# Earlier start of the second layer norm, smaller phase-boundary waits and a re-spread weight split in a fused AdaLN gated-delta and FFN kernel

A Trainium2 kernel in raw Bass, reviewed for correctness before it was run.

## The reference

~~~python
import numpy as np
import jax
import jax.numpy as jnp
def _softmax(x, axis=-1):
    return jax.nn.softmax(x, axis=axis)
def _gelu(x):
    return jax.nn.gelu(x, approximate=True)
def _silu(x):
    return jax.nn.silu(x)
def _sigmoid(x):
    return jax.nn.sigmoid(x)
def _layernorm(x, axis=-1, eps=1e-05):
    m = jnp.mean(x, axis=axis, keepdims=True)
    v = jnp.var(x, axis=axis, keepdims=True)
    return (x - m) / jnp.sqrt(v + eps)
def _scatter_add(tgt, idx, src, axis=0):
    return tgt.at[idx].add(src)
def _segment_sum(src, seg, n):
    return jax.ops.segment_sum(src, seg, n)
kernel_name = 'mk_adaln_d1_jaxref_r4_04c994'
def setup_inputs(seed: int=0):
    np.random.seed(seed)
    _w = jnp.asarray
    def _L0_attn_setup():
        import jax, jax.numpy as jnp
        import numpy as np
        B, T, HIDDEN = (2, 1024, 512)
        NUM_HEADS, HEAD_K, HEAD_V = (6, 64, 128)
        KEY_DIM, VALUE_DIM = (NUM_HEADS * HEAD_K, NUM_HEADS * HEAD_V)
        CONV_K, CHUNK, EPS = (4, 64, 1e-05)
        def short_conv(x, w):
            K = w.shape[1]
            xp = jnp.pad(x, ((0, 0), (K - 1, 0), (0, 0)))
            y = sum((xp[:, i:i + x.shape[1], :] * w[:, i] for i in range(K)))
            return jax.nn.silu(y)
        def l2norm(x):
            return x * jax.lax.rsqrt(jnp.sum(x * x, -1, keepdims=True))
        def _step(S, xs):
            qt, kt, vt, gt, bt = xs
            S = S * jnp.exp(gt)[..., None, None]
            pred = jnp.einsum('bhk,bhkv->bhv', kt, S)
            delta = (vt - pred) * bt[..., None]
            S = S + jnp.einsum('bhk,bhv->bhkv', kt, delta)
            return (S, jnp.einsum('bhk,bhkv->bhv', qt, S))
        def _chunk(S, xs):
            return jax.lax.scan(_step, S, xs)
        _chunk_ckpt = jax.checkpoint(_chunk)
        def gated_delta_rule(q, k, v, g, beta):
            b, t, h, dk = q.shape
            dv = v.shape[-1]
            q = l2norm(q) * dk ** (-0.5)
            k = l2norm(k)
            nc = t // CHUNK
            def to_scan(x):
                x = x.reshape(b, nc, CHUNK, *x.shape[2:])
                return jnp.moveaxis(x, 0, 2)
            xs = tuple(map(to_scan, (q, k, v, g, beta)))
            S0 = jnp.zeros((b, h, dk, dv), q.dtype)
            _, o = jax.lax.scan(_chunk_ckpt, S0, xs)
            return jnp.moveaxis(o, 2, 0).reshape(b, t, h, dv)
        key = jax.random.key(seed)
        ks = jax.random.split(key, 14)
        def lin(k, fi, fo):
            return jax.random.normal(k, (fi, fo), jnp.float32) / np.sqrt(fi)
        A = jax.random.uniform(ks[11], (NUM_HEADS,), minval=0.001, maxval=16.0)
        dt = jnp.exp(jax.random.uniform(ks[12], (NUM_HEADS,)) * (np.log(0.1) - np.log(0.001)) + np.log(0.001))
        dt = jnp.clip(dt, 0.0001)
        return {'hidden_states': jax.random.normal(ks[0], (B, T, HIDDEN), jnp.float32), 'Wq': lin(ks[1], HIDDEN, KEY_DIM), 'Wk': lin(ks[2], HIDDEN, KEY_DIM), 'Wv': lin(ks[3], HIDDEN, VALUE_DIM), 'Wa': lin(ks[4], HIDDEN, NUM_HEADS), 'Wb': lin(ks[5], HIDDEN, NUM_HEADS), 'Wg': lin(ks[6], HIDDEN, VALUE_DIM), 'Wo': lin(ks[7], VALUE_DIM, HIDDEN), 'conv_wq': jax.random.normal(ks[8], (KEY_DIM, CONV_K), jnp.float32) / np.sqrt(CONV_K), 'conv_wk': jax.random.normal(ks[9], (KEY_DIM, CONV_K), jnp.float32) / np.sqrt(CONV_K), 'conv_wv': jax.random.normal(ks[10], (VALUE_DIM, CONV_K), jnp.float32) / np.sqrt(CONV_K), 'A_log': jnp.log(A), 'dt_bias': dt + jnp.log(-jnp.expm1(-dt)), 'norm_weight': jnp.ones((HEAD_V,), jnp.float32)}
    _L0_attn_in = _L0_attn_setup()
    def _L0_ffn_setup():
        import jax, jax.numpy as jnp
        import numpy as np
        DIM_IN = 512
        DIM_HIDDEN = 2048
        key = jax.random.key(seed)
        k_x, k_g, k_u, k_d = jax.random.split(key, 4)
        s_in = 1.0 / np.sqrt(DIM_IN)
        s_hid = 1.0 / np.sqrt(DIM_HIDDEN)
        x = jax.random.normal(k_x, (4, 512, DIM_IN), dtype=jnp.float32)
        w_gate = jax.random.uniform(k_g, (DIM_HIDDEN, DIM_IN), jnp.float32, -s_in, s_in)
        w_up = jax.random.uniform(k_u, (DIM_HIDDEN, DIM_IN), jnp.float32, -s_in, s_in)
        w_down = jax.random.uniform(k_d, (DIM_IN, DIM_HIDDEN), jnp.float32, -s_hid, s_hid)
        return {'x': x, 'w_gate': w_gate, 'w_up': w_up, 'w_down': w_down}
    _L0_ffn_in = _L0_ffn_setup()
    _L0_c = _w((lambda *s: np.random.randn(*s).astype(np.float32) * 0.05)(4, 512))
    _L0_wmod = _w((lambda *s: np.random.randn(*s).astype(np.float32) * 0.05)(512, 6 * 512) * 512 ** (-0.5))
    _d = {'L0_attn_hidden_states': _L0_attn_in['hidden_states'], 'L0_attn_Wq': _L0_attn_in['Wq'], 'L0_attn_Wk': _L0_attn_in['Wk'], 'L0_attn_Wv': _L0_attn_in['Wv'], 'L0_attn_Wa': _L0_attn_in['Wa'], 'L0_attn_Wb': _L0_attn_in['Wb'], 'L0_attn_Wg': _L0_attn_in['Wg'], 'L0_attn_Wo': _L0_attn_in['Wo'], 'L0_attn_conv_wq': _L0_attn_in['conv_wq'], 'L0_attn_conv_wk': _L0_attn_in['conv_wk'], 'L0_attn_conv_wv': _L0_attn_in['conv_wv'], 'L0_attn_A_log': _L0_attn_in['A_log'], 'L0_attn_dt_bias': _L0_attn_in['dt_bias'], 'L0_attn_norm_weight': _L0_attn_in['norm_weight'], 'L0_ffn_w_gate': _L0_ffn_in['w_gate'], 'L0_ffn_w_up': _L0_ffn_in['w_up'], 'L0_ffn_w_down': _L0_ffn_in['w_down'], 'L0_c': _L0_c, 'L0_wmod': _L0_wmod}
    _x0 = _d['L0_attn_hidden_states']
    _d['L0_attn_hidden_states'] = jax.random.normal(jax.random.fold_in(jax.random.key(seed), 1), (4, 512, 512), dtype=_x0.dtype)
    del _x0
    return _d
def reference(L0_attn_hidden_states, L0_attn_Wq, L0_attn_Wk, L0_attn_Wv, L0_attn_Wa, L0_attn_Wb, L0_attn_Wg, L0_attn_Wo, L0_attn_conv_wq, L0_attn_conv_wk, L0_attn_conv_wv, L0_attn_A_log, L0_attn_dt_bias, L0_attn_norm_weight, L0_ffn_w_gate, L0_ffn_w_up, L0_ffn_w_down, L0_c, L0_wmod):
    def _L0_attn_ref(hidden_states, Wq, Wk, Wv, Wa, Wb, Wg, Wo, conv_wq, conv_wk, conv_wv, A_log, dt_bias, norm_weight):
        import jax, jax.numpy as jnp
        import numpy as np
        B, T, HIDDEN = (2, 1024, 512)
        NUM_HEADS, HEAD_K, HEAD_V = (6, 64, 128)
        KEY_DIM, VALUE_DIM = (NUM_HEADS * HEAD_K, NUM_HEADS * HEAD_V)
        CONV_K, CHUNK, EPS = (4, 64, 1e-05)
        def short_conv(x, w):
            K = w.shape[1]
            xp = jnp.pad(x, ((0, 0), (K - 1, 0), (0, 0)))
            y = sum((xp[:, i:i + x.shape[1], :] * w[:, i] for i in range(K)))
            return jax.nn.silu(y)
        def l2norm(x):
            return x * jax.lax.rsqrt(jnp.sum(x * x, -1, keepdims=True))
        def _step(S, xs):
            qt, kt, vt, gt, bt = xs
            S = S * jnp.exp(gt)[..., None, None]
            pred = jnp.einsum('bhk,bhkv->bhv', kt, S)
            delta = (vt - pred) * bt[..., None]
            S = S + jnp.einsum('bhk,bhv->bhkv', kt, delta)
            return (S, jnp.einsum('bhk,bhkv->bhv', qt, S))
        def _chunk(S, xs):
            return jax.lax.scan(_step, S, xs)
        _chunk_ckpt = jax.checkpoint(_chunk)
        def gated_delta_rule(q, k, v, g, beta):
            b, t, h, dk = q.shape
            dv = v.shape[-1]
            q = l2norm(q) * dk ** (-0.5)
            k = l2norm(k)
            nc = t // CHUNK
            def to_scan(x):
                x = x.reshape(b, nc, CHUNK, *x.shape[2:])
                return jnp.moveaxis(x, 0, 2)
            xs = tuple(map(to_scan, (q, k, v, g, beta)))
            S0 = jnp.zeros((b, h, dk, dv), q.dtype)
            _, o = jax.lax.scan(_chunk_ckpt, S0, xs)
            return jnp.moveaxis(o, 2, 0).reshape(b, t, h, dv)
        b, t, _ = hidden_states.shape
        q = short_conv(hidden_states @ Wq, conv_wq).reshape(b, t, NUM_HEADS, HEAD_K)
        k = short_conv(hidden_states @ Wk, conv_wk).reshape(b, t, NUM_HEADS, HEAD_K)
        v = short_conv(hidden_states @ Wv, conv_wv).reshape(b, t, NUM_HEADS, HEAD_V)
        beta = jax.nn.sigmoid(hidden_states @ Wb)
        g = -jnp.exp(A_log) * jax.nn.softplus(hidden_states @ Wa + dt_bias)
        o = gated_delta_rule(q, k, v, g, beta)
        gate = (hidden_states @ Wg).reshape(b, t, NUM_HEADS, HEAD_V)
        o = o * jax.lax.rsqrt(jnp.mean(o * o, -1, keepdims=True) + EPS) * norm_weight
        o = o * jax.nn.silu(gate)
        return o.reshape(b, t, VALUE_DIM) @ Wo
    def _L0_ffn_ref(x, w_gate, w_up, w_down):
        import jax, jax.numpy as jnp
        import numpy as np
        DIM_IN = 512
        DIM_HIDDEN = 2048
        gate = jnp.einsum('bsd,hd->bsh', x, w_gate)
        up = jnp.einsum('bsd,hd->bsh', x, w_up)
        gated = jax.nn.silu(gate) * up
        return jnp.einsum('bsh,dh->bsd', gated, w_down)
    x = L0_attn_hidden_states
    mod = (_silu(L0_c) @ L0_wmod).reshape(L0_c.shape[0], 6, 1, -1)
    sa, ca, ga, sb, cb, gb = (mod[:, 0], mod[:, 1], mod[:, 2], mod[:, 3], mod[:, 4], mod[:, 5])
    ga = (2 * (ga >= 0) - 1) * jnp.maximum(jnp.abs(ga), 0.25)
    gb = (2 * (gb >= 0) - 1) * jnp.maximum(jnp.abs(gb), 0.25)
    h = _layernorm(x, axis=-1) * (1 + ca) + sa
    x = x + ga * _L0_attn_ref(h, L0_attn_Wq, L0_attn_Wk, L0_attn_Wv, L0_attn_Wa, L0_attn_Wb, L0_attn_Wg, L0_attn_Wo, L0_attn_conv_wq, L0_attn_conv_wk, L0_attn_conv_wv, L0_attn_A_log, L0_attn_dt_bias, L0_attn_norm_weight)
    h = _layernorm(x, axis=-1) * (1 + cb) + sb
    x = x + gb * _L0_ffn_ref(h, L0_ffn_w_gate, L0_ffn_w_up, L0_ffn_w_down)
    return x
_drawn_inputs = setup_inputs
def setup_inputs(seed=0):
    import zlib
    import numpy as np
    out = dict(_drawn_inputs(seed))
    spreads = {'L0_attn_norm_weight': (1.0, 0.6)}
    factors = {'L0_attn_A_log': 3.091, 'L0_attn_Wa': 2.741}
    for name, (base, spread) in spreads.items():
        noise = np.random.default_rng([zlib.crc32(name.encode()), seed]).standard_normal(out[name].shape)
        drawn = base * np.exp(spread * noise) if base else spread * noise
        out[name] = jnp.asarray(drawn.astype(out[name].dtype))
    for name, factor in factors.items():
        out[name] = (out[name] * factor).astype(out[name].dtype)
    return out
~~~

## The kernel before

This version passed the check below.

Parts that the change does not touch are left out, as marked.

~~~python
import numpy as np
import concourse.bass as bass
from concourse import mybir
NB, SEQ, D, H, DK, DV, FF = 4, 512, 512, 6, 64, 128, 2048
NS = SEQ // 128
HEADS = [0, 2, 4, 1, 3, 5]
EPS = 1e-5
NT1 = 19
CONSTS = ["ident", "SG", "LE", "CH0", "CH1", "BO", "ON", "EP"]
def constants():
    i = np.arange(128)
    r, c = i[:, None], i[None, :]
    same = (r // 64) == (c // 64)
    m = {
        "ident": r == c,
        "SG": (r > c) & same,
        "LE": (r <= c) & same,
        "CH0": (r < 64) & (c >= 0),
        "CH1": (r >= 64) & (c >= 0),
        "BO": same,
        "ON": np.full((128, 128), 1.0 / 128),
        "EP": np.full((128, 128), EPS * DK),
# ... lines 23 to 31 left out
class Eng:
    def __init__(self, sem, serial=False):
        self.sem, self.n, self.q, self.seen, self.serial = sem, 0, [], {}, serial
    def wait(self, *toks):
        for t in toks:
# ... lines 37 to 44 left out
            if self.seen.get(id(sem), 0) < v:
                self.seen[id(sem)] = v
                self.q.append(lambda e, sem=sem, v=v: e.wait_ge(sem, v))
    def op(self, fn, *waits, inc=True):
        self.wait(*waits)
        if self.serial:
            self.wait((self.sem, self.n))
        if not inc:
            self.q.append(fn)
            return None
        self.n += 1
        self.q.append(lambda e: fn(e).then_inc(self.sem, 1))
        return (self.sem, self.n)
    def run(self, e):
        for f in self.q:
            f(e)
class Slot:
    def __init__(self, sem):
        self.sem, self.n = sem, 0
    def start(self, eng, out, in_, *waits):
        eng.wait(*waits)
        self.n += 16
        eng.q.append(lambda e: e.dma_start(out, in_).then_inc(self.sem, 16))
        return (self.sem, self.n)
class Ring:
# ... lines 70 to 74 left out
def build(nc, x, W1, cw, dtb, alog, nw, Wo, cT, wmod, wg, cst, out):
    f32, f32r = mybir.dt.float32, mybir.dt.float32r
    ALU, ACT = mybir.AluOpType, mybir.ActivationFunctionType
# ... lines 78 to 95 left out
    scrU = nc.dram_tensor("scrU", (16, 128, 15, 128), f32).ap()
    scrA = nc.dram_tensor("scrA", (NS, 96, 32, 32), f32).ap()
    scrP = nc.dram_tensor("scrP", (NS, 96, 32, 32), f32).ap()
    scrX = nc.dram_tensor("scrX", (16, 128, D), f32).ap()
    M = Map(16384)
    NC_ = len(CONSTS) * 128
    cs = M.new([128, NC_ + 512 + 8])
    C = {n: cs[:, i * 128:(i + 1) * 128] for i, n in enumerate(CONSTS)}
# ... lines 104 to 106 left out
    cwt = M.new([128, 12, 4])
    nwt = M.new([128, 1])
    dtbt, nexpA = M.new([128, H]), M.new([128, H])
    modT = M.new([128, 4, 4, NB])
    gnat = M.new([4, 2, D])
    g, nbeta, beta, nbg = (M.new([128, 16, H]) for _ in range(4))
    EX = M.new([128, NS, 4, 24])
    GC = M.new([128, NS, 2, NB, 3])
    mv, rs = M.new([128, 16, 2]), M.new([128, 16])
    st6 = M.new([128, 2, 6])
    kT = M.new([128, 3, NB * SEQ])
    P = M.new([128, NS, 24, 128])
    top = M.p
    A_ = Map(top)
# ... lines 121 to 125 left out
    Y = [A_.new([128, SEQ]) for _ in range(2)]
    O = [A_.new([128, SEQ]) for _ in range(3)]
    Am = A_.new([128, NS, 24, 32])
    GMT = A_.new([128, H, 128])
    EV = A_.new([128, H, 128])
# ... lines 131 to 136 left out
    S_ = Map(p_off)
    wm = [S_.new([128, 4, 512]) for _ in range(2)]
    modn = S_.new([4, 6, 512])
    X = [S_.new([128, D]) for _ in range(3)]
    XN = [S_.new([128, D]) for _ in range(2)]
    HF = [S_.new([128, 4, 128]) for _ in range(2)]
# ... lines 143 to 147 left out
    WH, WL = Whi + Wearly[0:2], Wlo + Wearly[2:4]
# ... lines 149 to 153 left out
    B_ = Map(top)
    S = B_.new([128, NB * 3, 128])
    Sg = B_.new([128, 3, 128])
    U = [B_.new([128, 9, 128]) for _ in range(2)]
    UG = [B_.new([128, H, 128]) for _ in range(2)]
# ... lines 159 to 166 left out
    OZh, OZl = B_.new([128, H, 128], f32r), B_.new([128, H, 128], f32r)
    Q2 = [B_.new([128, 3, 128]) for _ in range(3)]
    XB = [B_.new([128, D]) for _ in range(2)]
    Woh = B_.new([128, H, D], f32r)
    wol_off = B_.p
    Wot = B_.new([128, H, D])
    Wol = at(wol_off, [128, H, D], f32r)
    gaB = B_.new([128, NB, D])
    YB = [B_.new([128, D]) for _ in range(2)]
    assert B_.p <= 229216, B_.p
    yb_off = B_.p - 4096
    c0 = Map(p_off - 3 * NB * SEQ * 4)
    SI = [c0.new([128, 512]) for _ in range(2)]
    gbB = c0.new([128, NB, D])
    XC = [c0.new([128, D]) for _ in range(2)]
    yacc2 = c0.new([128, 4, D])
    assert c0.p <= p_off
    c0 = Map(p_off)
    Graw = c0.new([128, 3, 512])
    Gb = [c0.new([128, 3, 512], f32r) for _ in range(3)]
    yacc = at(c0.p, [128, 12, D])
    assert c0.p + 12 * 2048 <= top
    c0 = Map(a_after_h)
    XNC = [c0.new([128, D]) for _ in range(2)]
    hfc_off = c0.p
    HFC = [c0.new([128, 4, 128]) for _ in range(2)]
    XC += [at(hfc_off + i * 2048, [128, D]) for i in range(2)]
    FH = [c0.new([128, 512], f32r) for _ in range(4)]
    FL = [c0.new([128, 512], f32r) for _ in range(4)]
    GF = c0.new([128, 512])
    Gb += [c0.new([128, 3, 512], f32r) for _ in range(5)]
    assert c0.p <= 229216, c0.p
    Ghi, Glo = [Gb[0], Gb[2], Gb[4], Gb[6]], [Gb[1], Gb[3], Gb[5], Gb[7]]
    XF = [yacc[:, i, :] for i in range(4)]
    assert yb_off >= c0.p - 6144, (yb_off, c0.p)
    def ya(u):
        return yacc[:, u, :] if u < 12 else yacc2[:, u - 12, :]
    PSt = nc.alloc_psum_tensor("ps", [128, 8, 512], f32)
    def bank(i):
        return PSt[:, i, :]
    def pair(i):
        return PSt[:, 2 * i:2 * i + 2, 0:384].rearrange("p a (m t) -> p a m t", m=3)
    def heads(t):
        return t.rearrange("p (a m) t -> p a m t", a=2)
    nsem = [0]
    def sem():
        nsem[0] += 1
        return nc.alloc_semaphore(f"s{nsem[0]}")
    PE, V, SC, SY = (Eng(sem()) for _ in range(4))
    G = Eng(sem(), serial=True)
    def slots(n):
        return [Slot(sem()) for _ in range(n)]
    def bc(ap, axis, shape):
        return ap.unsqueeze(axis).broadcast_to(shape)
    def mm(o, l, r, start, stop, last=False, *waits):
        return PE.op(lambda e: e.matmul(o, l, r, start=start, stop=stop, skip_group_check=True), *waits, inc=last)
    def mm3(o, lh, ll, rh, rl, first, stop, last=False):
        mm(o, lh, rh, first, False)
        mm(o, ll, rh, False, False)
        return mm(o, lh, rl, False, stop, last)
    def tr(o, i, idn, last=False, *waits):
        return PE.op(lambda e: e.transpose(o, i, idn), *waits, inc=last)
    def act(o, i, f, *waits, **k):
        return SC.op(lambda e: e.activation(o, i, f, **k), *waits)
    def tt(E, o, a, b, op, *waits):
        return E.op(lambda e: e.tensor_tensor(o, a, b, op), *waits)
    def ts(E, o, a, s1, s2, o1, o2, *waits):
        if s2 is None:
            return E.op(lambda e: e.tensor_scalar(o, a, s1, None, o1), *waits)
        return E.op(lambda e: e.tensor_scalar(o, a, s1, s2, o1, o2), *waits)
    def stt(o, a, s, b, o1, o2, *waits):
        return V.op(lambda e: e.scalar_tensor_tensor(o, a, s, b, o1, o2), *waits)
    def cp(E, o, i, *waits):
        return E.op(lambda e: e.tensor_copy(o, i), *waits)
    SC.q.append(lambda e: e.preload_act_table_set("silu_and_others"))
    k_c, k_cw, k_nw, k_dt, k_al, k_cT, k_id = slots(7)
    x_slots = slots(3)
    x_ring = Ring(3)
    def load_x(u):
        s, b = u // 4, u % 4
        r, free = x_ring.take()
        return r, x_slots[r].start(SY, X[r][:, :], x[b, s * 128:(s + 1) * 128, :], free)
    order = [s * 4 + b for b in range(4) for s in range(4)]
    xl = [load_x(order[0]), load_x(order[1])]
    t_id = k_id.start(SY, cs[:, 0:128], cst[:, 0:128])
    t_ep = k_c.start(SY, cs[:, NC_ + 512:NC_ + 520], cst[:, NC_ + 512:NC_ + 520])
    t_cT = k_cT.start(SY, cTt[:, :, :], cT)
    wm_slots = slots(2)
    wm_ring = Ring(2)
    t_wm = []
# ... lines 257 to 260 left out
    load_mod(1)
    t_cst = Slot(sem()).start(SY, cs[:, 128:NC_ + 512], cst[:, 128:NC_ + 512])
    xl.append(load_x(order[2]))
    t_cw = k_cw.start(SY, cwt[:, :, :], cw)
    t_nw = k_nw.start(SY, nwt[:, :], nw)
    t_dt = k_dt.start(SY, dtbt[:, :], dtb)
    t_al = k_al.start(SY, nexpA[:, :], alog)
    tiles = [0, 9, 1, 10, 2, 11, 3, 12, 4, 13, 5, 14, 6, 7, 8]
    WSEQ = [0, 1, 2, 3] + [4 + n for n in tiles]
    w_slots = slots(2)
    w_ring = Ring(2)
    wh_ring = Ring(4)
# ... lines 273 to 275 left out
    t_silu = act(cTt[:, :, :], cTt[:, :, :], ACT.Silu, t_cT)
    SC.q.append(lambda e: e.preload_act_table_set("natural_log_exp_and_others"))
    t_nexp0 = act(nexpA[:, :], nexpA[:, :], ACT.Exp, t_al)
    t_nexp = ts(V, nexpA[:, :], nexpA[:, :], -1.0, None, ALU.mult, None, t_nexp0)
    bfree = [[] for _ in range(8)]
    def split_w(j, ld):
        r, t = ld
        h, free = wh_ring.take()
        a = act(WH[h][:, :, :], Wraw[r][:, :, :], ACT.Copy, t, free)
        b = tt(V, WL[h][:, :, :], Wraw[r][:, :, :], WH[h][:, :, :].bitcast(f32), ALU.subtract, a, free)
        w_ring.free[r] = [b]
        return h, b
# ... lines 288 to 310 left out
    def rstd(u, src, t_src):
# ... lines 312 to 316 left out
        return act(rs[:, u:u + 1], rs[:, u:u + 1], ACT.Exp, l, scale=-0.5)
    def norms(us, src, stats, XNs, HFs, i_sh, i_sc, t_mod, ring, base, res):
        N, st = len(us), {}
        for n in range(N + 4):
# ... lines 321 to 453 left out
    SQ = [at(w_off, [128, 3, SEQ]), at(w_off + 6144, [128, 3, SEQ])]
# ... lines 455 to 549 left out
    def inverse_1(s):
# ... lines 551 to 561 left out
        E = []
# ... lines 563 to 633 left out
    def merge(s):
# ... lines 635 to 637 left out
        for b in range(5):
            if b:
                hb = slice(b * 6 - 6, b * 6)
                p, free = pairs.take()
                PE.wait(free, v, tT)
                for h_ in range(6):
                    t2 = mm(PSt[:, 4 + 2 * p + h_ // 3, (h_ % 3) * 64:(h_ % 3) * 64 + 64], GMT[:, h_, :],
                            EV[:, h_, :].rearrange("p (c t) -> p c t", c=2)[:, :, 32:64], True, True, h_ == 5)
                gm_free, ev_free = [t2], [t2]
                for c in range(2):
                    q, w = slice(64 * c, 64 * c + 32), slice(64 * c + 32, 64 * c + 64)
                    src = PSt[q, 4 + 2 * p:6 + 2 * p, 0:192].rearrange("p a (m c t) -> p a m c t", m=3, c=2)[:, :, :, c, :]
                    a = cp(V, heads(P[:, s, hb, :])[q, :, :, w], src, t2, tT)
                pfree(p, a)
                t_P[(s, b - 1)] = a
            if b < 4:
# ... lines 654 to 657 left out
                for c in range(2):
                    for h_ in range(6):
                        t = mm(PSt[64 * c:64 * c + 32, 4 + 2 * p + c, h_ * 32:h_ * 32 + 32],
                               Am[:, s, b * 6 + h_, :], P[:, s, b * 6 + h_, 64 * c + 32:64 * c + 64], True, True,
                               h_ == 5)
                for c in range(2):
                    q, w = slice(64 * c, 64 * c + 32), slice(64 * c + 32, 64 * c + 64)
                    v = act(EV[q, :, w], PSt[q, 4 + 2 * p + c, 0:192].rearrange("p (h t) -> p h t", h=6), ACT.Copy, t,
                            ev_free)
                pfree(p, v)
            yield
    lanes = [[(0, 1, k_norm()), (5, 1, inverse_1(0)), (12, 1, inverse_1(1)), (19, 1, inverse_1(2)),
              (26, 1, inverse_1(3)), (33, 1, merge(0)), (39, 1, merge(1)), (49, 1, merge(2)), (54, 1, merge(3))],
# ... lines 671 to 674 left out
    def begin(slot):
        for l, lane in enumerate(lanes):
            if running[l] is None and lane and lane[0][0] <= slot:
                running[l] = lane.pop(0)
            left[l] = running[l][1] if running[l] else 0
    def side(l, n=99):
        while running[l] and left[l] and n:
            left[l] -= 1
            n -= 1
            if next(running[l][2], "end") == "end":
                running[l] = None
                if lanes[l] and lanes[l][0][0] <= slot:
                    running[l] = lanes[l].pop(0)
                    left[l] += 1
    slot = 0
    SC.q.append(lambda e: e.preload_act_table_set("silu_and_others"))
    ahead = [project(*nxt, 0)]
    for n, tile in enumerate(tiles):
        for b in range(4):
            begin(slot)
            h = nxt[0]
            if b == 0 and n < 14:
                nxt_ = next_w(5 + n)
            if b < 3:
                ahead.append(project(*nxt, b + 1))
                if (n, b) == (14, 1):
                    p_end = ahead[-1][1]
                if b == 2:
                    wh_ring.free[h] = [ahead[-1][1]]
                    if n < 14:
                        nxt = nxt_
            elif n < 14:
                ahead.append(project(*nxt, 0))
            i, t = ahead.pop(0)
            o, free = o_ring.take()
            if tile >= 9:
                a = act(O[o][:, :], bank(i), ACT.Silu, t, free)
                pr.free[i] = [a]
            else:
                y, a = conv(i, t, 3 + tile, between=lambda: side(1, 1))
                a = act(O[o][:, :], Y[y][:, :], ACT.Silu, a, free)
                y_ring.free[y] = [a]
            store_unit(o, a, tile, b)
            side(0)
            side(1)
            side(2)
            slot += 1
    while any(running) or any(lanes):
        begin(99)
        for l in range(3):
            side(l)
    t_sb, t_cb, t_gn = mods["sb"], mods["cb"], mods["gn"]
    SC.q.append(lambda e: e.preload_act_table_set("natural_log_exp_and_others"))
    allA = [(E_.sem, E_.n) for E_ in (PE, V, SC, G)] + [o_ring.free]
    def stores(u, lo, hi):
        return [t_scrU[(k, u % 4)] for k in range(lo, hi)]
    u_slots, u_ring, g_slots, g_ring = slots(2), Ring(2), slots(2), Ring(2)
    xb_slots, xb_ring = slots(2), Ring(2)
    ul, gl, xbl, got = {}, {}, {}, {}
    def load_u(u):
        r, free = u_ring.take()
        ul[u] = (r, u_slots[r].start(SY, U[r][:, :, :], scrU[u, :, 0:9], p_end, stores(u, 0, 9), free))
    def load_g(u):
        r, free = g_ring.take()
        gl[u] = (r, g_slots[r].start(SY, UG[r][:, :, :], scrU[u, :, 9:15], p_end, stores(u, 9, 15), free))
    def load_xb(u):
        s, b = u // 4, u % 4
        r, free = xb_ring.take()
        xbl[u] = (r, xb_slots[r].start(SY, XB[r][:, :], x[b, s * 128:(s + 1) * 128, :], allA, free))
    load_u(0)
    load_g(0)
    load_u(1)
    t_wo = slots(1)[0].start(SY, Wot[:, :, :], Wo, allA)
    load_g(1)
    load_xb(0)
    load_xb(1)
    for E_ in (V, SC, G):
        E_.wait(allA)
    t_s0 = G.op(lambda e: e.memset(S[:, :, :], 0.0))
    t_d0 = G.op(lambda e: e.memset(dl[:, :, :], 0.0))
    def gate_rows(n, dst, step=2):
        for b in range(NB):
            p, free = pairs.take()
            bk = bank(4 + step * p)
            t = mm(bk, sel[:, b * 128:(b + 1) * 128], gnat[:, n, :], True, True, True, free, t_gn)
            a = act(dst[:, b, :], bk, ACT.Copy, t)
            pfree(p, a)
        return a
    def setup_b():
        o["t_ga"] = gate_rows(0, gaB)
        yield
        a = act(Wot[:, :, :], Wot[:, :, :], ACT.Copy, t_wo, t_nw, scale=nwt[:, 0:1])
        a = act(Woh[:, :, :], Wot[:, :, :], ACT.Copy, a)
        o["t_wo"] = tt(G, Wol[:, :, :], Wot[:, :, :], Woh[:, :, :].bitcast(f32), ALU.subtract, a)
        yield
    o = {}
    assert UG_end <= top + 3 * 8192
    st = {k: [] for k in ("gmb", "eb", "kbg", "qg", "pan", "sg", "d", "o", "o2", "r", "ot", "oz", "ozs")}
    r2 = {n: Ring(2) for n in ("Kd", "Vb", "QgT", "WT", "PAT")}
    r2["Q2"] = Ring(3)
    st["d"], st["o"] = [pr.free[0], pr.free[1]], [pr.free[2], pr.free[3]]
    t_S = {b: t_s0 for b in range(NB)}
    def prep(u):
        s, b = u // 4, u % 4
        r, t_u = ul[u]
        col = slice(b * SEQ + s * 128, b * SEQ + s * 128 + 128)
        sc_ = lambda ap: bc(ap.rearrange("p (a m) -> p m a", a=2), 3, [128, 3, 2, 64])
        ex = lambda n: EX[:, s, n, b * 6:b * 6 + 6]
        q3 = lambda bk: bk[:, 0:384].rearrange("p (m a t) -> p m a t", m=3, a=2)
        o = {}
        gm = decay_mult(V, u, GMb, st["gmb"])
        p, free = pairs.take()
        PE.wait(free)
        for m in range(3):
            t0 = tr(bank(4 + 2 * p)[:, m * 128:m * 128 + 128], kT[:, m, col], ident, m == 2)
        PE.wait(t_u)
        for m in range(3):
            t = tr(bank(5 + 2 * p)[:, m * 128:m * 128 + 128], U[r][:, m, :], ident, m == 2)
        n_, free = r2["Kd"].take()
        o["Kd"] = n_
        t_kbg = tt(V, Kbg[:, :, :, :], q3(bank(4 + 2 * p)), sc_(nbg[:, u, :]), ALU.mult, t0, t_ex[s], st["kbg"])
        o["t_kd"] = tt(V, Kd[n_][:, :, :, :], q3(bank(4 + 2 * p)), sc_(ex(1)), ALU.mult, free)
        t_qg = tt(V, Qg[:, :, :, :], q3(bank(5 + 2 * p)), sc_(ex(0)), ALU.mult, t, st["qg"])
        pfree(p, t_qg)
        n_, free = r2["Q2"].take()
        o["Q2"] = n_
        o["t_q2"] = tt(G, Q2[n_][:, :, :], U[r][:, 0:3, :], U[r][:, 0:3, :], ALU.mult, t_u, free)
        yield
        gm, e = decay_exp(gm, GMb, Eb[:, :, :], st["eb"])
        st["gmb"] = [gm]
        yield
        p, free = pairs.take()
        PE.wait(free)
        for h_ in range(6):
            t = tr(PSt[:, 4 + 2 * p + h_ // 3, (h_ % 3) * 128:(h_ % 3) * 128 + 128], U[r][:, 3 + h_, :], ident, h_ == 5)
        n_, free = r2["Vb"].take()
        o["Vb"] = n_
        o["t_vb"] = tt(V, heads(Vb[n_][:, :, :]), pair(2 + p),
                       bc(beta[:, u, :].rearrange("p (a m) -> p a m", a=2), 3, [128, 2, 3, 128]), ALU.mult, t, free)
        pfree(p, o["t_vb"])
        yield
        p, free = pairs.take()
        PE.wait(free)
        for m in range(3):
            for par in range(2):
                q = slice(64 * par, 64 * par + 64)
                t = mm(PSt[:, 4 + 2 * p + par, m * 128:m * 128 + 128], U[r][q, m, :], kT[q, m, col], True, True,
                       m == 2 and par == 1)
        u_ring.free[r] = [t, o["t_q2"]]
        if u + 2 < 16:
            load_u(u + 2)
        a_s = tt(V, heads(PAn[:, :, :]), pair(2 + p), heads(Eb[:, :, :]), ALU.mult, t, e, st["pan"])
        pfree(p, a_s)
        st["eb"] = [a_s]
        yield
        p, free = pairs.take()
        PE.wait(free, t_qg, t_kbg, t_P[(s, b)])
        for m in range(3):
            tr(bank(4 + 2 * p)[:, m * 128:m * 128 + 128], Qg[:, m, :, :].rearrange("p a t -> p (a t)"), ident)
        for m in range(3):
            for par in range(2):
                t = mm(PSt[64 * par:64 * par + 64, 5 + 2 * p, m * 128:m * 128 + 128], Kbg[:, m, par, :],
                       P[:, s, b * 6 + par * 3 + m, :], True, True, m == 2 and par == 1)
        st["kbg"], st["qg"] = [t], [t]
        n_, free = r2["QgT"].take()
        o["QgT"] = n_
        act(QgT[n_][:, :, :].rearrange("p m t -> p (m t)"), bank(4 + 2 * p)[:, 0:384], ACT.Copy, t, free)
        n_, free = r2["WT"].take()
        o["WT"] = n_
        o["t_wt"] = act(WT[n_][:, :, :].rearrange("p m t -> p (m t)"), bank(5 + 2 * p)[:, 0:384], ACT.Copy, free)
        pfree(p, o["t_wt"])
        yield
        p, free = pairs.take()
        PE.wait(free, a_s)
        for h_ in range(6):
            t = tr(PSt[:, 4 + 2 * p + h_ // 3, (h_ % 3) * 128:(h_ % 3) * 128 + 128], PAn[:, h_, :], ident, h_ == 5)
        st["pan"] = [t]
        n_, free = r2["PAT"].take()
        o["PAT"] = n_
        le = C["LE"].unsqueeze(1).unsqueeze(1).broadcast_to([128, 2, 3, 128])
        o["t_pat"] = tt(V, heads(PAT[n_][:, :, :]), pair(2 + p), le, ALU.mult, t, free)
        pfree(p, o["t_pat"])
        got[u] = o
        yield
    dl_w = [[t_d0], [t_d0]]
    dl_r = [[], []]
    ho = lambda t: t[:, :, :].rearrange("p (a m) t -> p a (m t)", a=2)
    def rec(u):
# ... lines 863 to 871 left out
        for c in range(2):
# ... lines 873 to 893 left out
            for m in range(3):
                for par in range(2):
                    w = slice(64 * par, 64 * par + 64)
                    t_s = mm(PSt[w, 4 + 2 * p, m * 128:m * 128 + 128], kd[q, m, par, :], dl[q, par * 3 + m, :],
                             True, True, m == 2 and par == 1)
            a = tt(V, S[:, b * 3:b * 3 + 3, :], Sg[:, :, :],
                   bank(4 + 2 * p)[:, 0:384].rearrange("p (m t) -> p m t", m=3), ALU.add, t_s, t_sg, t_o1)
# ... lines 901 to 903 left out
            for m in range(3):
                for par in range(2):
                    h_ = par * 3 + m
                    t_o = mm(PSt[:, 2 + par, m * 128 + 64 * c:m * 128 + 64 * c + 64], dl[:, h_, :], pa[:, h_, q],
                             False, True, m == 2 and par == 1)
            dl_r[c] = [t_o]
            if c == 0:
                yield
        st["d"] = [t_dl]
        for n in ("Kd", "Vb", "QgT", "WT", "PAT"):
            r2[n].free[o[n]] = [t_o]
        a = act(ho(OT), PSt[:, 2:4, 0:384], ACT.Copy, t_o, st["ot"])
        st["o"] = [a]
        o["t_o2"] = tt(G, O2[:, :, :], OT[:, :, :], OT[:, :, :], ALU.mult, a, st["o2"])
        gr, t_g_ = gl[u]
        o["t_og"] = tt(G, OT[:, :, :], OT[:, :, :], UG[gr][:, :, :], ALU.mult, o["t_o2"], t_g_)
        g_ring.free[gr] = [o["t_og"]]
        if u + 2 < 16:
            load_g(u + 2)
        yield
    x1_slots, x1_ring = slots(2), Ring(2)
    t_x1 = {}
    def post(u):
        s, b = u // 4, u % 4
# ... lines 928 to 930 left out
        for par in range(2):
            mm(PSt[:, 4 + 2 * p + par, 0:384], C["ON"], O2[:, 3 * par:3 * par + 3, :], True, False)
        for par in range(2):
            w = slice(64 * par, 64 * par + 64)
            t = mm(PSt[:, 4 + 2 * p + par, 0:384], C["EP"][w, :], Q2[r["Q2"]][w, :, :], False, True, par == 1)
        st["o2"] = [t]
        r2["Q2"].free[r["Q2"]] = [t]
        a = act(ho(R), PSt[:, 4 + 2 * p:6 + 2 * p, 0:384], ACT.Ln, t, st["r"])
        pfree(p, a)
        a = act(R[:, :, :], R[:, :, :], ACT.Exp, a, scale=-0.5)
        yield
        a = tt(V, OZ[:, :, :], OT[:, :, :], R[:, :, :], ALU.mult, a, r["t_og"], st["oz"])
        st["ot"] = [a]
        st["r"] = [a]
        hi = act(OZh[:, :, :], OZ[:, :, :], ACT.Copy, a, st["ozs"])
        yield
        lo = tt(V, OZl[:, :, :], OZ[:, :, :], OZh[:, :, :].bitcast(f32), ALU.subtract, hi, st["ozs"])
        st["oz"] = [lo]
        yield
        p, free = pairs.take()
        PE.wait(free, lo, o["t_wo"])
        for h_ in range(6):
            t = mm3(bank(4 + 2 * p), OZh[:, h_, :], OZl[:, h_, :], Woh[:, h_, :], Wol[:, h_, :], h_ == 0, h_ == 5,
                    h_ == 5)
        st["ozs"] = [t]
        xr, t_x = xbl[u]
        k, free = x1_ring.take()
        a = tt(V, YB[k][:, :], bank(4 + 2 * p), gaB[:, b, :], ALU.mult, t, o["t_ga"], free)
        pfree(p, a)
        a = tt(G, YB[k][:, :], YB[k][:, :], XB[xr][:, :], ALU.add, a, t_x)
        xb_ring.free[xr] = [a]
        yield
        t_r = rstd(u, YB[k][:, :], [a])
        t_x1[u] = x1_slots[k].start(SY, scrX[u], YB[k][:, :], a)
        x1_ring.free[k] = [t_x1[u], t_r]
        if u + 2 < 16:
            load_xb(u + 2)
        yield
    graw_slot = slots(1)[0]
    graw_free = []
    gw = Ring(4)
    def split_ff(r, t):
        nonlocal graw_free
        a = act(Ghi[r][:, :, :], Graw[:, :, :], ACT.Copy, t, gw.free[r])
        b_ = tt(V, Glo[r][:, :, :], Graw[:, :, :], Ghi[r][:, :, :].bitcast(f32), ALU.subtract, a, gw.free[r])
        graw_free = [b_]
        return b_
    def load_ff(j):
        t = graw_slot.start(SY, Graw[:, :, :], wg[j], graw_free)
        r, free = gw.take()
        return r, split_ff(r, t)
    fw = {}
    def weave(*gens):
        gens = [g_ for g_ in gens if g_ is not None]
        while gens:
            for g_ in list(gens):
                if next(g_, "end") == "end":
                    gens.remove(g_)
    t_hc = {}
    f_norm = Ring(2)
    HF0 = [at(top + 8192 + i * 2048, [128, 4, 128]) for i in range(2)]
    def first_norms():
        f_norm.free = [[st["o"]], [st["o"]]]
        return norms(order[0:4], lambda n: (XF[n], xf[n], None), False, [None, None], HF0, 2, 3,
                     [t_sb, t_cb, last_rec], f_norm, 2, t_hc)
    weave(setup_b(), prep(0))
    for u in range(17):
        weave(rec(u) if u < 16 else None, prep(u + 1) if u < 15 else None, post(u - 1) if u else None,
              first_norms() if u == 16 else None)
        if u == 8:
            p_read = (PE.sem, PE.n)
            t_graw = graw_slot.start(SY, Graw[:, :, :], wg[0], p_read)
        if u == 14:
            p_read = (PE.sem, PE.n)
            xf_slots = slots(4)
            xf = [xf_slots[s].start(SY, XF[s], scrX[s * 4], t_x1[s * 4], p_read) for s in range(4)]
        if u == 15:
            last_rec = [(E_.sem, E_.n) for E_ in (PE, V, SC, G)]
            for n in range(4):
                xf[n] = ts(V, XF[n], XF[n], mv[:, n * 4, 0:1], rs[:, n * 4:n * 4 + 1], ALU.subtract, ALU.mult, xf[n],
                           (SC.sem, SC.n))
        if u == 10:
            fw[0] = (gw.take()[0], split_ff(0, t_graw))
            fw[1] = (gw.take()[0], graw_slot.start(SY, Graw[:, :, :], wg[1], graw_free))
    allB = [(E_.sem, E_.n) for E_ in (PE, V, SC, G)] + [xb_ring.free, u_ring.free, g_ring.free]
    gw.free[3] = [x1_ring.free]
    for E_ in (V, SC, G, SY):
        E_.wait(allB)
    SC.q.append(lambda e: e.preload_act_table_set("silu_and_others"))
    hf_free[:] = [[], []]
    xn_free[:] = [[], []]
    n_ring = Ring(2)
    n_ring.free = [pairs.free[1], pairs.free[1]]
    pairs.free = [pairs.free[0] + pairs.free[1]] * 2
    xc_slots, xc_ring = slots(4), Ring(4)
    def load_xc(u, *w):
        r, free = xc_ring.take()
        return r, xc_slots[r].start(SY, XC[r][:, :], scrX[u], t_x1[u], free, *w)
    xl = {}
    def src_c(n):
        rd = []
        r, t = xl[n + 4]
        xc_ring.free[r] = rd
        return XC[r][:, :], t, rd
    def norm_c():
        xc_ring.n = 2
        xl[4] = load_xc(order[4])
        for n, _ in enumerate(norms(order[4:], src_c, False, XNC, HFC, 2, 3, [t_sb, t_cb], n_ring, 6, t_hc)):
            if n + 5 < 16:
                xl[n + 5] = load_xc(order[n + 5])
            yield
    nrm = norm_c()
    next(nrm)
    next(nrm)
    fw[1] = (1, split_ff(1, fw[1][1]))
    t_gb = gate_rows(1, gbB, 1)
    gub = Ring(4)
    gub.free = [[st["d"]], [st["d"]], f_norm.free[0], f_norm.free[1]]
    yb = Ring(2)
    yb.free = [[pairs.free[0]], [pairs.free[1]]]
    si_ring, f_ring = Ring(2), Ring(4)
    gf_free = []
    t_y = {}
    outs = []
    xo = {}
    NG = 8
    def gate_up(q, b, step):
        nonlocal gf_free
        fs = []
        for jj in range(2):
            w, tw = fw[2 * q + jj]
            i1, free1 = gub.take()
            i2, free2 = gub.take()
            PE.wait(free1, free2, tw, t_hc[12 + b])
            for n, i in ((0, i1), (1, i2)):
                for k in range(4):
                    kk = slice(k * 128, (k + 1) * 128)
                    t = mm3(bank(i), Ghi[w][:, n, kk], Glo[w][:, n, kk], Hhi[:, b, k, :], Hlo[:, b, k, :], k == 0,
                            k == 3, k == 3)
                if n == 0:
                    z, free = si_ring.take()
                    t_si = act(SI[z][:, :], bank(i), ACT.Silu, t, free)
                    gub.free[i] = [t_si]
            a = tt(V, GF[:, :], bank(i2), SI[z][:, :], ALU.mult, t, t_si, gf_free)
            gub.free[i2] = [a]
            si_ring.free[z] = [a]
            k, free = f_ring.take()
            hi = act(FH[k][:, :], GF[:, :], ACT.Copy, a, free)
            lo = tt(V, FL[k][:, :], GF[:, :], FH[k][:, :].bitcast(f32), ALU.subtract, hi, free)
            gf_free = [lo]
            fs.append((k, w, lo))
            step()
        return fs
    def down(q, b, fs, step):
        for s in range(4):
            u = s * 4 + b
            i, free = yb.take()
            PE.wait(free, fs[0][2], fs[1][2])
            for n, (k, w, _) in enumerate(fs):
                tk = slice(s * 128, (s + 1) * 128)
                t = mm3(bank(4 + i), FH[k][:, tk], FL[k][:, tk], Ghi[w][:, 2, :], Glo[w][:, 2, :], n == 0, n == 1,
                        n == 1)
            if q == 0:
                t_y[u] = cp(V, ya(u), bank(4 + i), t, t_hc[12])
            else:
                t_y[u] = tt(V, ya(u), bank(4 + i), ya(u), ALU.add, t, t_y[u])
            yb.free[i] = [t_y[u]]
            if q == NG - 1:
                r, t_x = xo[u]
                a = tt(V, ya(u), ya(u), gbB[:, b, :], ALU.mult, t_y[u], t_gb)
                a = tt(V if u == 15 else G, ya(u), ya(u), XC[r][:, :], ALU.add, a, t_x)
                xc_ring.free[r] = [a]
                outs.append(Slot(sem()).start(SY, out[b, s * 128:(s + 1) * 128, :], ya(u), a))
            step()
        for k, w, _ in fs:
            f_ring.free[k] = [t]
        if b == 3:
            for k, w, _ in fs:
                gw.free[w] = [t]
    pend = None
    for q in range(NG):
        for b in range(4):
            if q == 0 and b:
                while 12 + b not in t_hc:
                    next(nrm)
            fs = gate_up(q, b, (lambda: (next(nrm, None), next(nrm, None))) if (q, b) == (0, 0) else (lambda: None))
            if pend is not None:
                down(*pend, (lambda: next(nrm, None)) if q == 0 else (lambda: None))
            pend = (q, b, fs)
            if q == NG - 1:
                for s in range(4):
                    xo[s * 4 + b] = load_xc(s * 4 + b)
            if b == 1 and q + 1 < NG:
                for j in (2 * q + 2, 2 * q + 3):
                    fw[j] = load_ff(j)
            if q == 0 and b == 3:
                for _ in nrm:
                    pass
                yb.n, yb.i = 4, 1
                yb.free += [[t_hc[15]], [t_hc[15]]]
                xc_ring.n, xc_ring.free = 4, xc_ring.free[0:2] + [[t_hc[15]], [t_hc[15]]]
    down(*pend, lambda: None)
    SY.wait(outs)
    with nc.Block() as block:
        @block.sync
        def _(e):
            SY.run(e)
        @block.tensor
        def _(e):
            PE.run(e)
        @block.vector
        def _(e):
            V.run(e)
        @block.scalar
        def _(e):
            SC.run(e)
        @block.gpsimd
        def _(e):
            G.run(e)
def tiles(w, n):
    return np.ascontiguousarray(w.reshape(4, 128, n, 128).transpose(2, 1, 0, 3))
def kernel(**inputs):
    import concourse.bacc as bacc
    from concourse.bass_utils import run_bass_kernel_spmd
    v = {k: np.asarray(a) for k, a in inputs.items()}
    A = lambda n: v["L0_attn_" + n]
    wab = np.zeros((D, 128), np.float32)
    wab[:, 0:6] = A("Wa")[:, HEADS]
    wab[:, 6:12] = A("Wb")[:, HEADS]
# ... lines 1160 to 1165 left out
    gate, up = tiles(v["L0_ffn_w_gate"].T, 16), tiles(v["L0_ffn_w_up"].T, 16)
    down = v["L0_ffn_w_down"].T.reshape(16, 128, 1, D)
    arrays = {
        "x": v["L0_attn_hidden_states"],
# ... lines 1170 to 1173 left out
        "nw": A("norm_weight").reshape(128, 1),
        "Wo": A("Wo").reshape(H, DV, D)[HEADS].transpose(1, 0, 2),
        "cT": v["L0_c"].T.reshape(4, 128, 4).transpose(1, 0, 2),
        "wmod": v["L0_wmod"].reshape(4, 128, 6 * D).transpose(1, 0, 2),
        "wf": np.concatenate([gate.reshape(16, 128, 1, D), up.reshape(16, 128, 1, D), down], axis=2),
        "cst": constants(),
    }
    arrays = {k: np.ascontiguousarray(a) for k, a in arrays.items()}
    nc = bacc.Bacc("TRN2", target_bir_lowering=False, num_devices=1)
    h = {k: nc.dram_tensor("in_" + k, a.shape, mybir.dt.from_np(a.dtype), kind="ExternalInput").ap()
         for k, a in arrays.items()}
    out = nc.dram_tensor("out", (NB, SEQ, D), mybir.dt.float32, kind="ExternalOutput").ap()
    build(nc, h["x"], h["W1"], h["cw"], h["dtb"], h["alog"], h["nw"], h["Wo"], h["cT"], h["wmod"], h["wf"], h["cst"],
          out)
    r = run_bass_kernel_spmd(nc, [{"in_" + k: a for k, a in arrays.items()}], core_ids=[0])
    return r.results[0]["out"]
~~~

## The change

The change shortens the seams between the three phases of the kernel. The attention phase no longer makes `V`, `SC` and `G` wait at its start for the last projection stores; the `Wot` and `XB` loads, the `Q2` ring and the copy into `Woh` wait for them instead, and the output weight split is cut into head pairs beside the first recurrence step. Six rather than four tiles of the second layer norm are reloaded and normalised ahead of time, the first norm steps and the `gbB` gate rows move before or into the last post step, and the remaining norm steps are spread through the first FFN gate/up matmuls.

~~~diff
--- before.py
+++ after.py
@@ -196,9 +196,9 @@
     GF = c0.new([128, 512])
     Gb += [c0.new([128, 3, 512], f32r) for _ in range(5)]
     assert c0.p <= 229216, c0.p
     Ghi, Glo = [Gb[0], Gb[2], Gb[4], Gb[6]], [Gb[1], Gb[3], Gb[5], Gb[7]]
-    XF = [yacc[:, i, :] for i in range(4)]
+    XF = [yacc[:, i, :] for i in range(6)]
     assert yb_off >= c0.p - 6144, (yb_off, c0.p)
     def ya(u):
         return yacc[:, u, :] if u < 12 else yacc2[:, u - 12, :]
     PSt = nc.alloc_psum_tensor("ps", [128, 8, 512], f32)
@@ -724,9 +724,10 @@
         for l in range(3):
             side(l)
     t_sb, t_cb, t_gn = mods["sb"], mods["cb"], mods["gn"]
     SC.q.append(lambda e: e.preload_act_table_set("natural_log_exp_and_others"))
-    allA = [(E_.sem, E_.n) for E_ in (PE, V, SC, G)] + [o_ring.free]
+    o_done = list(o_ring.free)
+    allA = [(E_.sem, E_.n) for E_ in (PE, V, SC, G)]
     def stores(u, lo, hi):
         return [t_scrU[(k, u % 4)] for k in range(lo, hi)]
     u_slots, u_ring, g_slots, g_ring = slots(2), Ring(2), slots(2), Ring(2)
     xb_slots, xb_ring = slots(2), Ring(2)
@@ -739,13 +740,13 @@
         gl[u] = (r, g_slots[r].start(SY, UG[r][:, :, :], scrU[u, :, 9:15], p_end, stores(u, 9, 15), free))
     def load_xb(u):
         s, b = u // 4, u % 4
         r, free = xb_ring.take()
-        xbl[u] = (r, xb_slots[r].start(SY, XB[r][:, :], x[b, s * 128:(s + 1) * 128, :], allA, free))
+        xbl[u] = (r, xb_slots[r].start(SY, XB[r][:, :], x[b, s * 128:(s + 1) * 128, :], allA, o_done, free))
     load_u(0)
     load_g(0)
     load_u(1)
-    t_wo = slots(1)[0].start(SY, Wot[:, :, :], Wo, allA)
+    t_wo = slots(1)[0].start(SY, Wot[:, :, :], Wo, allA, o_done)
     load_g(1)
     load_xb(0)
     load_xb(1)
     for E_ in (V, SC, G):
@@ -762,17 +763,20 @@
         return a
     def setup_b():
         o["t_ga"] = gate_rows(0, gaB)
         yield
-        a = act(Wot[:, :, :], Wot[:, :, :], ACT.Copy, t_wo, t_nw, scale=nwt[:, 0:1])
-        a = act(Woh[:, :, :], Wot[:, :, :], ACT.Copy, a)
-        o["t_wo"] = tt(G, Wol[:, :, :], Wot[:, :, :], Woh[:, :, :].bitcast(f32), ALU.subtract, a)
-        yield
+        for h_ in (0, 2, 4):
+            w, wh, wl_ = Wot[:, h_:h_ + 2, :], Woh[:, h_:h_ + 2, :], Wol[:, h_:h_ + 2, :]
+            a = act(w, w, ACT.Copy, t_wo, t_nw, scale=nwt[:, 0:1])
+            a = act(wh, w, ACT.Copy, a, o_done)
+            o["t_wo"] = tt(G, wl_, w, wh.bitcast(f32), ALU.subtract, a)
+            yield
     o = {}
     assert UG_end <= top + 3 * 8192
     st = {k: [] for k in ("gmb", "eb", "kbg", "qg", "pan", "sg", "d", "o", "o2", "r", "ot", "oz", "ozs")}
     r2 = {n: Ring(2) for n in ("Kd", "Vb", "QgT", "WT", "PAT")}
     r2["Q2"] = Ring(3)
+    r2["Q2"].free = [[o_done] for _ in range(3)]
     st["d"], st["o"] = [pr.free[0], pr.free[1]], [pr.free[2], pr.free[3]]
     t_S = {b: t_s0 for b in range(NB)}
     def prep(u):
         s, b = u // 4, u % 4
@@ -985,31 +989,43 @@
         while gens:
             for g_ in list(gens):
                 if next(g_, "end") == "end":
                     gens.remove(g_)
-    t_hc = {}
+    t_hc, t_gb = {}, None
     f_norm = Ring(2)
     HF0 = [at(top + 8192 + i * 2048, [128, 4, 128]) for i in range(2)]
     def first_norms():
+        nonlocal t_gb
         f_norm.free = [[st["o"]], [st["o"]]]
-        return norms(order[0:4], lambda n: (XF[n], xf[n], None), False, [None, None], HF0, 2, 3,
-                     [t_sb, t_cb, last_rec], f_norm, 2, t_hc)
-    weave(setup_b(), prep(0))
+        for n, _ in enumerate(norms(order[0:4], lambda n: (XF[n], xf[n], None), False, [None, None], HF0, 2, 3,
+                                    [t_sb, t_cb, last_rec], f_norm, 2, t_hc)):
+            if n == 3:
+                SC.wait(last_rec)
+                t_gb = gate_rows(1, gbB)
+            yield
+    sb = setup_b()
+    next(sb)
+    weave(prep(0))
     for u in range(17):
         weave(rec(u) if u < 16 else None, prep(u + 1) if u < 15 else None, post(u - 1) if u else None,
-              first_norms() if u == 16 else None)
+              f_gen if u == 16 else sb if u == 0 else None)
         if u == 8:
             p_read = (PE.sem, PE.n)
             t_graw = graw_slot.start(SY, Graw[:, :, :], wg[0], p_read)
+        if u == 13:
+            p_read = (PE.sem, PE.n)
+            xf_slots = slots(6)
+            xf = [xf_slots[n].start(SY, XF[n], scrX[order[n]], t_x1[order[n]], p_read) for n in range(6)]
         if u == 14:
-            p_read = (PE.sem, PE.n)
-            xf_slots = slots(4)
-            xf = [xf_slots[s].start(SY, XF[s], scrX[s * 4], t_x1[s * 4], p_read) for s in range(4)]
+            for n in range(6):
+                v = order[n]
+                xf[n] = ts(V, XF[n], XF[n], mv[:, v, 0:1], rs[:, v:v + 1], ALU.subtract, ALU.mult, xf[n],
+                           (SC.sem, SC.n))
         if u == 15:
             last_rec = [(E_.sem, E_.n) for E_ in (PE, V, SC, G)]
-            for n in range(4):
-                xf[n] = ts(V, XF[n], XF[n], mv[:, n * 4, 0:1], rs[:, n * 4:n * 4 + 1], ALU.subtract, ALU.mult, xf[n],
-                           (SC.sem, SC.n))
+            f_gen = first_norms()
+            for _ in range(3):
+                next(f_gen)
         if u == 10:
             fw[0] = (gw.take()[0], split_ff(0, t_graw))
             fw[1] = (gw.take()[0], graw_slot.start(SY, Graw[:, :, :], wg[1], graw_free))
     allB = [(E_.sem, E_.n) for E_ in (PE, V, SC, G)] + [xb_ring.free, u_ring.free, g_ring.free]
@@ -1027,24 +1043,25 @@
         r, free = xc_ring.take()
         return r, xc_slots[r].start(SY, XC[r][:, :], scrX[u], t_x1[u], free, *w)
     xl = {}
     def src_c(n):
+        if n < 2:
+            return XF[n + 4], xf[n + 4], None
         rd = []
         r, t = xl[n + 4]
         xc_ring.free[r] = rd
         return XC[r][:, :], t, rd
     def norm_c():
         xc_ring.n = 2
-        xl[4] = load_xc(order[4])
+        xl[6], xl[7] = load_xc(order[6]), load_xc(order[7])
         for n, _ in enumerate(norms(order[4:], src_c, False, XNC, HFC, 2, 3, [t_sb, t_cb], n_ring, 6, t_hc)):
-            if n + 5 < 16:
+            if n >= 3 and n + 5 < 16:
                 xl[n + 5] = load_xc(order[n + 5])
             yield
     nrm = norm_c()
     next(nrm)
     next(nrm)
     fw[1] = (1, split_ff(1, fw[1][1]))
-    t_gb = gate_rows(1, gbB, 1)
     gub = Ring(4)
     gub.free = [[st["d"]], [st["d"]], f_norm.free[0], f_norm.free[1]]
     yb = Ring(2)
     yb.free = [[pairs.free[0]], [pairs.free[1]]]
@@ -1070,8 +1087,9 @@
                 if n == 0:
                     z, free = si_ring.take()
                     t_si = act(SI[z][:, :], bank(i), ACT.Silu, t, free)
                     gub.free[i] = [t_si]
+                    step()
             a = tt(V, GF[:, :], bank(i2), SI[z][:, :], ALU.mult, t, t_si, gf_free)
             gub.free[i2] = [a]
             si_ring.free[z] = [a]
             k, free = f_ring.take()
@@ -1090,9 +1108,9 @@
                 tk = slice(s * 128, (s + 1) * 128)
                 t = mm3(bank(4 + i), FH[k][:, tk], FL[k][:, tk], Ghi[w][:, 2, :], Glo[w][:, 2, :], n == 0, n == 1,
                         n == 1)
             if q == 0:
-                t_y[u] = cp(V, ya(u), bank(4 + i), t, t_hc[12])
+                t_y[u] = cp(V, ya(u), bank(4 + i), t, t_hc[5])
             else:
                 t_y[u] = tt(V, ya(u), bank(4 + i), ya(u), ALU.add, t, t_y[u])
             yb.free[i] = [t_y[u]]
             if q == NG - 1:
@@ -1106,17 +1124,19 @@
             f_ring.free[k] = [t]
         if b == 3:
             for k, w, _ in fs:
                 gw.free[w] = [t]
+    def steps(n):
+        return lambda: [next(nrm, None) for _ in range(n)]
     pend = None
     for q in range(NG):
         for b in range(4):
             if q == 0 and b:
                 while 12 + b not in t_hc:
                     next(nrm)
-            fs = gate_up(q, b, (lambda: (next(nrm, None), next(nrm, None))) if (q, b) == (0, 0) else (lambda: None))
+            fs = gate_up(q, b, steps(0 if q else 1 if b else 2))
             if pend is not None:
-                down(*pend, (lambda: next(nrm, None)) if q == 0 else (lambda: None))
+                down(*pend, steps(0))
             pend = (q, b, fs)
             if q == NG - 1:
                 for s in range(4):
                     xo[s * 4 + b] = load_xc(s * 4 + b)
@@ -1128,9 +1148,9 @@
                     pass
                 yb.n, yb.i = 4, 1
                 yb.free += [[t_hc[15]], [t_hc[15]]]
                 xc_ring.n, xc_ring.free = 4, xc_ring.free[0:2] + [[t_hc[15]], [t_hc[15]]]
-    down(*pend, lambda: None)
+    down(*pend, steps(0))
     SY.wait(outs)
     with nc.Block() as block:
         @block.sync
         def _(e):
~~~

## The check

The check is the build for the chip, then a run in the instruction-level simulator with its race detector on. The run must end, and the outputs must be finite and agree with the reference within bounds. The ways it can end:

A. it passes
B. a data race: two accesses to the same memory (SBUF, PSUM or DRAM) that nothing orders, a PSUM bank conflict among them
C. a semaphore race: a wait that different increments can meet, or an increment or clear that is not ordered with a wait and can change what the wait sees
D. deadlock or hang: instructions wait on each other for ever, whether the build finds the cycle, the simulator stops, or the run times out
E. NaN or inf turns up in an output or on the way
F. wrong values: finite, but they differ from the reference by more than the check allows
G. a read of memory that was never written or still holds another tile's data, or an access out of bounds
H. the build refuses the kernel: no space, an operand or instruction that the hardware rules do not allow, or a check of the builder such as low-precision accumulation
I. the chip stops the program with an error

## The review, before the run

**`XF` over `P`.**
- `yacc` starts 24576 bytes into `P` (`Graw` plus three `Gb`), which is where `P[:, 2]` starts at 12288 bytes per `s`. Six tiles of 2048 bytes fill exactly `P[:, 2]`.
- Its last readers are rec(8..11). The loads after u=13 wait on `p_read`, which already covers prep(14). Prep(15), still to come, reads only `P[:, 3]`.
- `t_x1[order[n]]` needs units 0, 4, 8, 12, 1, 5. Unit 12 is stored by post(12), which ends in trip 13.
- The in-place `ts` after u=14 waits for each load and `(SC.sem, SC.n)`, so `rs` of unit 12 is ready.

**Overwrite of `XF`.**
- `down` at q=0 writes `ya(0)`, `ya(4)` and so on after `t_hc[5]`. Unit 5 is `order[5]`, the last reader of `XF`, and its token follows its transposes.
- The key exists, because `while 12 + b not in t_hc` has already forced `t_hc[13]`.

**`o_done`.**
- Summing the visible sizes, with the usual ones for hidden buffers, puts `O` about 81920 to 88064 bytes past `top`. That range meets only the end of `Q2`, `XB` and the start of `Woh`.
- Each is guarded: the `Q2` ring starts with `o_done`, `load_xb` waits for it, and `act(wh, w, ACT.Copy, a, o_done)` waits for it.
- If hidden buffers pushed `O` higher, it would reach `Wot`, whose load also waits. `gaB` is out of reach.
- Phase C reuses these bytes after `allB`, which includes engines that waited on `o_done`.

**Weight split.**
- `Wol` shares bytes with `Wot`. Each pair is scaled, copied to `Woh`, then subtracted in place, chained by tokens.
- `G` is serial, so the final `o["t_wo"]` implies all three pairs. They are issued in trip 0; post(0) runs in trip 1.

**`gate_rows(1, gbB)`.**
- `gbB` lies in `kT` bytes 4096 to 12288, last read by prep(15). `SC.wait(last_rec)` covers that.
- Its matmuls use banks 4 and 6 through `pairs`. Post(15) holds no pair across a yield, so the ring stays consistent.
- `n_ring` takes `pairs.free[1]` for banks 6 and 7. `yb` gets both pair tokens for banks 4 and 5, enough without the old phase C call.
- The Trainium skill's PSUM page says two engines must not touch the same bank and quadrant together; the tokens above keep them apart.

**Early norm steps.**
- `first_norms` is now a generator, so its body runs at the first `next`, after `last_rec` is set and rec(15) has set `st["o"]` for banks 2 and 3.
- `HF0` and `Hhi[:, 0]` cover `S`, `Sg` and `U[0]`, all finished by `last_rec`.
- The first three steps now precede post(15) on PE. The first norms as a whole are safe beside post(15) only if `Hlo[:, 0]` misses `O2`, `OT`, `R` and `OZ`. Those allocations are hidden, but the old version also let post(15) run beside these writes with only `last_rec`.

**`norm_c` counts.**
- Tiles 6 and 7 are preloaded. `xl[8]` is loaded after step 3 for `src_c(4)`, into the slot that `src_c(2)` returned at step 2, the same one-step lag as before.
- Steps issued: 2, then 2×4=8 in (0,0), 4 in (0,1), and the last 2 of 16 in (0,2). Each `12 + b` key exists in time.
- The extra `step()` between gate and up uses banks 6 and 7 only.

**Deadlock and semaphores.** Every token names an operation issued earlier in program order, so the in-order queues cannot form a cycle. Slot counts only rise, each reuse ordered behind the previous transfer. Two more semaphores are small against the 256 on the core, of which some are reserved.

**Numerics.** The arithmetic is unchanged; only its order in time moves.

**Least trusted place.** `src_c` returns `None` as its third value while `XNC` is a real buffer. The hidden body of `norms` must key on that value rather than on `XNs`. The existing `(XF[n], xf[n], None)` suggests it does. The hidden layout under `Hlo[:, 0]` comes second.

A 84%, B 7%, C 1%, D 1%, E 0.5%, F 2%, G 1%, H 3%, I 0.5%.

Forecast: A

## The result

The version passed the check.

## Why

The run passed: nothing was reported by the race detector, and the outputs were finite and within bounds. No earlier try and no run with a part left out is shown. The slips below are therefore reasoned from the code and were not run.

**Six tiles in `XF`.** `Graw` and three `Gb` tiles take 4 × 6144 = 24576 bytes from `p_off`. One `s` of `P` is 24 × 128 × 4 = 12288 bytes, so `yacc` starts at `P[:, 2]`, and six tiles of 2048 bytes fill it exactly. Trip u runs rec(u) and prep(u+1), and both read `P`, so `P[:, 2]` is last read by rec(11) in trip 11. The loads wait for `p_read` taken after trip 13. A seventh tile would have landed on heads 0 to 3 of `P[:, 3]`, last read by rec(12) in trip 12. The bytes that prep(15) still reads in trip 14, heads 18 to 23, begin 9216 bytes into `P[:, 3]`; a load onto those under this `p_read` would be a data race.

**Which units are stored.** `order` begins 0, 4, 8, 12, 1, 5. Trip u runs post(u-1), so `t_x1[12]` first exists after trip 13. Placing the loads after trip 12 would have failed on a missing key while the program was being built.

**Early norm steps.** `first_norms` is now a generator, so its first line runs at the first `next(f_gen)`. By then rec(15) has set `st["o"]`, which frees banks 2 and 3, and `last_rec` is assigned. Three steps use n = 0, 1, 2. The fourth, in trip 16, issues the gate rows.

**Gate rows and banks.** `gate_rows(1, gbB)` now uses step 2, so pair p writes bank 4 + 2p, inside the pair whose token it holds. With the old step 1, pair 1 would have written bank 5, which belongs to pair 0, while post(15) could still be reading it.

**The XC ring in `norm_c`.** Tiles 6 and 7 fill both slots. `if n >= 3 and n + 5 < 16` makes `xl[8]` the next load, into the slot that `src_c(2)` returned at step 2, the same one-step lag as before. Without `n >= 3`, `xl[5]` would have gone into slot 0 with nothing ordering it behind the transfer for `xl[6]`.

**Norm steps issued.** There are 12 + 4 = 16. Two run before the loop, 2 × 4 in (0,0), four in (0,1) and the rest in (0,2). The `while 12 + b not in t_hc` loop catches any shortfall. The added `step()` falls between the gate group and the up group and uses banks 6 and 7.

**`o_done`.** G writes `Q2` in prep, and its end, which meets `O`, first in prep(2). The line `r2["Q2"].free = [[o_done] for _ in range(3)]` makes the first write of each `Q2` buffer wait for the last stores. On `Woh` the same wait is a second guard: `t_wo` completes only after SY has waited for `o_done`.

**Other doubled guards.** The copy into `ya(u)` waits for the down matmul, which follows the `XF` transposes in PE order, so `t_hc[5]` is not the only order there. `SC.wait(last_rec)` before the gate rows is likewise backed by PE order, since in the lines shown only PE reads `kT` in this phase.

**The weight split.** Each head pair is scaled, copied and subtracted on its own bytes. G is serial, so the last `o["t_wo"]` covers all three pairs.

**Not settled.** The full layout of the second map, the body of `norms` and the contents of `Hlo[:, 0]` are in lines left out. The pass is the evidence that they fit. How much time the change saves is not shown.

## On a chip

No run on a chip is shown, and the pass says nothing about whether the seams became shorter. The Trainium skill's PSUM page says that two engines on one bank and quadrant at once raise an error and can corrupt data; the bank tokens in the code are what prevents that, and how fully the detector checks every such pair is not shown.

## The review in hindsight

The forecast was right. The deciding step was to place the six `XF` tiles byte for byte on `P[:, 2]` and date its last reader, then to check that unit 12 is stored in trip 13. Counting the norm steps and the lag in the XC ring closed the second risk.

One inference was weaker than written. "The key exists, because `while 12 + b not in t_hc` has already forced `t_hc[13]`" shows that step order reaches unit 5. It does not show that `norms` records a key for every unit, which lies in lines left out; the visible code before the change reads only keys 12 to 15. The run settles it.

The review also credited some waits as the guard where a second order exists: `t_wo` already implies `o_done` for `Woh`, and the down matmul already follows the `XF` transposes on PE.

The semaphore remark compared two more with 256 without a total. The worry about `None` from `src_c` was a fair choice for least trusted place; the pass is strong evidence that the hidden body handles it.

## What to carry to other kernels

When a prefetch is moved earlier or widened, compute the bytes it lands on, find the last reader of those bytes by trip, and check that the wait token was taken after that trip. When a broad barrier is narrowed, list every later writer to the memory the dropped wait protected, and every later reader too where that wait covered a write, and check each for a direct or transitive wait. When work moves to a place that shares PSUM banks under different tokens, recompute which bank each token covers.
